# Pairwise feature-interaction tower with embedding look-ups and a final MLP

A Trainium2 kernel in raw Bass, and a series of changes to it. Each change is traced through the code, then its result is given.

The kernel scores 512 rows in four chunks of 128, each made of four blocks of 32 rows, and each block passes through seven pair tiles. The tensor engine selects pair sums, contracts them into x1, turns x1 and x, and contracts over D. ACT and DVE square, round to hi and lo parts, and copy PSUM results to SBUF, while GpSimd gathers embedding rows that one-hot matmuls against small tables do not supply. The look-ups, x turns and contractions share `g_bank` and `misc_bank`. Counting semaphores such as `xblk_done`, `g_act`, `g_dve` and `picked` order each write after the reads of the earlier contents.

## The inputs

The reference program's inputs, by name, type and shape:

~~~text
dense_ctx: float32 [512, 16]
ids: int32 [512, 39]
tbl_0: float32 [125000, 16]
tbl_1: float32 [12500, 16]
tbl_2: float32 [1250, 16]
tbl_3: float32 [1000, 16]
tbl_4: float32 [1250, 16]
tbl_5: float32 [1000, 16]
tbl_6: float32 [125000, 16]
tbl_7: float32 [1250, 16]
tbl_8: float32 [1250, 16]
tbl_9: float32 [125000, 16]
tbl_10: float32 [125000, 16]
tbl_11: float32 [12500, 16]
tbl_12: float32 [1250, 16]
tbl_13: float32 [125000, 16]
tbl_14: float32 [1000, 16]
tbl_15: float32 [125000, 16]
tbl_16: float32 [1250, 16]
tbl_17: float32 [1000, 16]
tbl_18: float32 [1250, 16]
tbl_19: float32 [1250, 16]
tbl_20: float32 [1000, 16]
tbl_21: float32 [1250, 16]
tbl_22: float32 [1000, 16]
tbl_23: float32 [125000, 16]
tbl_24: float32 [125000, 16]
tbl_25: float32 [1250, 16]
tbl_26: float32 [1250, 16]
tbl_27: float32 [125000, 16]
tbl_28: float32 [1000, 16]
tbl_29: float32 [125000, 16]
tbl_30: float32 [1250, 16]
tbl_31: float32 [1000, 16]
tbl_32: float32 [1250, 16]
tbl_33: float32 [1000, 16]
tbl_34: float32 [1250, 16]
tbl_35: float32 [125000, 16]
tbl_36: float32 [125000, 16]
tbl_37: float32 [1250, 16]
tbl_38: float32 [1250, 16]
W_top1: float32 [272, 512]
b_top1: float32 [512]
W_top2: float32 [512, 256]
b_top2: float32 [256]
W_top3: float32 [256, 1]
L0_rec_W0: float32 [1, 1521, 128]
L0_rec_W1: float32 [1, 4992, 128]
~~~

## The kernel

This version passes the check below. Parts that the changes do not touch are left out, as marked.

~~~python
from contextlib import ExitStack
import concourse.bass as bass
from concourse import mybir
F32 = mybir.dt.float32
BF16 = mybir.dt.bfloat16
F16 = mybir.dt.float16
F32R = mybir.dt.float32r
I32 = mybir.dt.int32
U8 = mybir.dt.uint8
ACT = mybir.ActivationFunctionType
ALU = mybir.AluOpType
B, M, D = 512, 39, 16
H = 128
CH = 128
NCH = B // CH
BB = 32
NB = CH // BB
GB = 8
NG = BB // GB
COLS = BB * D
P3 = 3 * M
PAIRS = M * (M + 1) // 2
NT = -(-PAIRS // 128)
FULL = NT - 1
LEFT = PAIRS - 128 * FULL
ROWS = [128] * FULL + [96]
DVE_ROUNDS = (1, 3, 5)
ACT_TO = [n - sum(m < n for m in DVE_ROUNDS) for n in range(NT + 1)]
DVE_TO = [n - ACT_TO[n] for n in range(NT + 1)]
LAG = 2
LAG1 = 4
CUTS = (0, 32, 39)
SEAMS = (1,)
SPLIT_AT = (4, 6)
TURNS = ((0, 5), (5, 11), (11, 16))
G_AT = 4
G_KEPT = 2
XT_AT = 4
SPREAD_AT = 5
MO = M + 1
QB = GB // 2
QC = MO * QB
HALF = D * QB
XBUFS = 3
K = NCH * NB
TILES = NT * K
RING = 4
RING2 = 8
HOT = 5
LATER = 4
DENSE, F1, F2 = 16, 512, 256
M1, M2 = F1 // 128, F2 // 128
SP = 125
VOCAB = [125000, 12500, 1250, 1000, 1250, 1000, 125000, 1250, 1250, 125000, 125000, 12500, 1250, 125000, 1000, 125000,
         1250, 1000, 1250, 1250, 1000, 1250, 1000, 125000, 125000, 1250, 1250, 125000, 1000, 125000, 1250, 1000, 1250,
         1000, 1250, 125000, 125000, 1250, 1250]
ORDER = [f for v in (1250, 1000) for f in range(M) if VOCAB[f] == v] + [f for f in range(M) if VOCAB[f] > 1250]
SETS = [(0, 8, 10), (8, 8, 10), (16, 9, 8)]
PAIRS_OF = [rows // 2 for _, _, rows in SETS]
E = 3 * 16
NS = 25
PARTS = (0, 3, 2, 2)
LATE_AT = (NT + 1, 2 * NT + 3)
IDS_HELD = 24
LOOK_AT = 4
SLOTS = LATER * sum(PARTS)
HEAD_SLOTS = 16
PIECES = ((0, 16), (16, NS), (NS, M))
ACT_FIELDS = 5
def build_tower(nc, ids, tables, pair_w_a, pair_w_b, touches, select, w1, w_top1, w_dense, w_top2, b_top2, w_top3,
                dense_t, ident_b, ident_f, own_row, ident_h, row_ids, small_tables, y):
    with ExitStack() as ctx:
        def sb(name, shape, dt=F32):
            return ctx.enter_context(nc.sbuf_tensor(name, shape, dt))
        def bank(name):
            return ctx.enter_context(nc.psum_tensor(name, [128, 512], F32))
        def sem(name):
            return ctx.enter_context(nc.semaphore(name))
        ids_sb = sb("ids_sb", [128, NCH * M], I32)
        pair_w_hi = sb("pair_w_hi", [128, NT, H], F32R)
        pair_w_lo = sb("pair_w_lo", [128, FULL, H], F32R)
        sel = sb("sel", [P3, NT, 128], BF16)
        odd = sb("odd", [128, NCH, NS], I32)
        later_ids = sb("later_ids", [SP, IDS_HELD, CH], F16)
        row_id = sb("row_id", [SP, len(SETS), max(PAIRS_OF)])
        tab_parts0 = sb("tab_parts0", [SP, 8, 10, 3, D], BF16)
        tab_parts1 = sb("tab_parts1", [SP, 8, 10, 3, D], BF16)
        half_h = sb("half_h", [128, NCH, NS], F16)
        eye_h = sb("eye_h", [128, 128], F16)
        later_hot = sb("later_hot", [SP, HOT, LATER, CH], BF16)
        later_low = sb("later_low", [128, LATER * max(PARTS) * D], I32)
        wt1 = sb("wt1", [128, 2, F1])
        wtd = sb("wtd", [128, F1])
        wt2 = sb("wt2", [128, M1, F2])
        bt2 = sb("bt2", [128, M2])
        wt3 = sb("wt3", [128, M2])
        dense_sb = sb("dense_sb", [128, B])
        dense_h1 = sb("dense_h1", [128, M1, B - CH])
        idb = sb("idb", [128, 128], BF16)
        idf = sb("idf", [128, 128])
        emb = sb("emb", [128, NCH * M * D])
        rest = sb("rest", [128, M * D])
        later_looked = rest[:, 0:LATER * max(PARTS) * E].rearrange("b (f q d) -> b f q d", q=3, d=D)
        parts = sb("parts", [128, D, 3, M], BF16)
        x3 = sb("x3", [P3, 2, NB * NG * 2, D, QB], BF16)
        own = sb("own", [128, QB])
        xblk = sb("xblk", [128, XBUFS, NG, QB, MO])
        with ExitStack() as early:
            def sb_early(name, shape, dt=F32):
                return early.enter_context(nc.sbuf_tensor(name, shape, dt))
            wa = sb_early("wa", [128, NT, H])
            wb = sb_early("wb", [128, NT, H])
            touch = sb_early("touch", [128, NT, M])
            half_i = sb_early("half_i", [128, NCH, NS], I32)
            looked = sb_early("looked", [128, NS, 3, D])
            low_word = sb_early("low_word", [128, NS * D], I32)
            tab = [sb_early(f"tab{n}", [SP, w, rows, D]) for n, (_, w, rows) in enumerate(SETS)]
            tab_parts = [tab_parts0, tab_parts1, sb_early("tab_parts2", [SP, *SETS[2][1:], 3, D], BF16)]
            onehot = [sb_early(f"onehot{n}", [SP, PAIRS_OF[n], SETS[n][1], CH], BF16) for n in range(len(SETS))]
            pair_w = sb_early("pair_w", [128, NT, H])
        prod = sb("prod", [128, RING, COLS])
        prod_hi = sb("prod_hi", [128, RING2, COLS], F32R)
        prod_lo = sb("prod_lo", [128, RING2, COLS], F32R)
        g_sb = sb("g_sb", [128, 2, MO, CH])
        x1h = sb("x1h", [H, COLS])
        x1_t = sb("x1_t", [128, NG * H])
        z2 = emb[:, 0:CH]
        h1 = emb[:, CH:CH + F1].rearrange("p (m b) -> p m b", m=M1)
        y_sb = emb[0:1, CH + F1:CH + F1 + B]
        h2 = dense_sb[:, 0:M2 * CH].rearrange("p (m b) -> p m b", m=M2)
        w1_sb = sb("w1_sb", [128, M, H])
        pair_bank = [bank("pair_bank0"), bank("pair_bank1")]
        turn_bank = bank("turn_bank")
        x1_banks = [bank("x1_bank0"), bank("x1_bank1")]
        g_bank = [bank("g_bank0"), bank("g_bank1")]
        misc_bank = bank("misc_bank")
# ... lines 137 to 164 left out
        mlp_in = sem("mlp_in")
        dense_in = sem("dense_in")
        dense_mm = sem("dense_mm")
        dense_dve = sem("dense_dve")
        dense_act = sem("dense_act")
        h1_sum = sem("h1_sum")
        gathered = [[sem(f"gathered{c}_{p}") for p in range(len(SPLIT_AT) if c else 1)] for c in range(NCH)]
        split_first_done = sem("split_first_done")
        split_left = sem("split_left")
        split_mid = sem("split_mid")
        split_done = sem("split_done")
        turned = sem("turned")
        x3_a = sem("x3_a")
# ... lines 178 to 210 left out
        y_out = sem("y_out")
        def wait(eng, s, value):
            if value > 0:
                eng.wait_ge(s, value)
        def upper(ap):
            return ap.bitcast(BF16).rearrange("p (n two) -> p n two", two=2)[:, :, 1]
        def by_d(ap):
            return ap.rearrange("p (i d) -> p d i", d=D)
        def low_bytes(ap):
            return ap.rearrange("p f r d -> p (f r d)").bitcast(U8).rearrange(
                "p (n d four) -> p n four d", d=D, four=4)[:, :, 0:2, :]
        def pieces(c):
            return len(PIECES) + c * len(SPLIT_AT)
        def wait_whole(eng, c, f1):
            if c == 0 or PARTS[c]:
                eng.wait_ge(words_done, lookups(c) if c or f1 == M else sum(f + w <= f1 for f, w, _ in SETS))
            if c:
                for p in range(len(SPLIT_AT)):
                    if CUTS[p + 1] <= f1:
                        eng.wait_ge(gathered[c][p], 16 * (CUTS[p + 1] - max(CUTS[p], first_gathered(c))))
            elif f1 == M:
                eng.wait_ge(gathered[0][0], gathers(0))
        def piece(c, f1):
            return pieces(c - 1) + CUTS.index(f1) if c else [end for _, end in PIECES].index(f1) + 1
        def piece_of(c, f):
            return [f < end for end in CUTS[1:]].index(True) if c else 0
        def rows_before(n):
            return sum(PAIRS_OF[:n])
        def halved(bank):
            return bank[0:SP, :].bitcast(F16)
        def bank_fields(n):
            w = SETS[n][1]
            m = -(-w // 2)
            return (look_bank[n][0], 0, m), (look_bank[n][1], m, w - m)
        def looked_rows(bank, fields, row):
            return bank[:, 0:fields * 2 * E].rearrange("b (f r e) -> b f r e", r=2, e=E)[:, :, row, :]
        def nth(c, part):
            return sum(PARTS[:c]) + part
        def picks(c, part):
            return len(SETS) + nth(c, part) + 1
        def first_gathered(c):
            return LATER * PARTS[c] if c else NS
        def look_step(c, part):
            return ((c - 1) * NB + part + (c > 1 and PARTS[c] < 3)) * NT + LOOK_AT
        def look_at(n):
            return [(c, part) for c in range(1, NCH) for part in range(PARTS[c]) if look_step(c, part) == n]
        def looks_ahead_of(n):
            return sum(look_step(c, part) < n for c in range(1, NCH) for part in range(PARTS[c]))
        def hot_at(n):
            return [(c, part, r) for c in range(1, NCH) for part in range(PARTS[c]) for r in range(HOT)
                    if max(look_step(c, part) - 6 + r, (c - 1) * NB * NT) == n]
        def later_cols(f):
            return g_bank[f // 2][:, f % 2 * 2 * E:(f % 2 + 1) * 2 * E]
        def later_rows(half, row):
            return looked_rows(g_bank[half], 2, row)
        def turned_x1(k):
            return x1_banks[0 if k == K - 1 else k % 2]
        def lookups(c):
            return len(SETS) + sum(parts > 0 for parts in PARTS[:c + 1])
        def gathers(c):
            return 16 * (M - first_gathered(c))
        def turn_banks(c):
            return (x1_banks[0], misc_bank, pair_bank[0]) if c else (turn_bank, misc_bank, pair_bank[0])
        def turned_x(c, part):
            d0, d1 = TURNS[part]
            return (x3[:, c % 2, :, d0:d1, :].rearrange("p g d b -> p d g b"),
                    turn_banks(c)[part][0:P3, 0:(d1 - d0) * CH // 2].bitcast(BF16).rearrange(
                        "p (d g b) -> p d g b", g=NB * NG * 2, b=QB))
        def ended(k):
            return (k + 1) % NB == 0 and (k + 1) // NB in SEAMS
        def block_rows(k):
            return x3[:, k // NB % 2, k % NB * NG * 2:(k % NB + 1) * NG * 2, :, :].rearrange("p g d b -> p (g d b)")
        def hi(n):
            return prod_hi[0:ROWS[n % NT], n % RING2, :]
        def lo(n):
            return prod_lo[:, n % RING2, :] if n % NT < FULL else prod_hi[32:64, n % RING2, :]
        def g_cols(k, pair, half):
            b0 = (k % NB) * BB + pair * 2 * GB
            return g_sb[:, k // NB % 2, :, b0:b0 + 2 * GB].rearrange("p i (g h b) -> p i g h b", g=2, b=QB)[:, :, :, half, :]
        def g_out(k, pair, half):
            if k == K - 1 and pair == 1:
                return (turned_x1(k) if half else misc_bank)[:, 0:2 * QC]
            if pair == 1 and not ended(k):
                return x1_banks[k % 2][:, 0:2 * QC] if half else misc_bank[:, QC:3 * QC]
            return g_bank[half][:, 0:2 * QC]
        def g_bank_cols(k, pair, half):
            return g_out(k, pair, half).rearrange("p (g b i) -> p i g b", g=2, b=QB)
        def x1_halves(k):
            return (slice(0, COLS // 2), slice(COLS // 2, COLS)) if k == K - 1 else (slice(0, COLS),)
# ... lines 300 to 336 left out
        def _(pool):
            pool.wait_ge(ids_in, 16)
            for c in range(NCH):
                for f in range(first_gathered(c), M):
                    at = (c * M + f) * D
                    pool.indirect_dma_start(
                        out=emb[:, at:at + D], out_offset=None, in_=tables[f],
                        in_offset=bass.IndirectOffsetOnAxis(ap=ids_sb[:, c * M + f:c * M + f + 1], axis=0),
                    ).then_inc(gathered[c][piece_of(c, f)], 16)
        @block.tensor
        def _(pe):
            def turn(c, part):
                pe.wait_ge(split_first_done, pieces(c))
                pe.wait_ge(split_mid, pieces(c))
                pe.wait_ge(split_done, pieces(c))
                kept = 2 * (c * NB - (1 if c in SEAMS else 2))
                if c and part == 0:
                    pe.wait_ge(g_dve, kept)
                if c and part == 1:
                    pe.wait_ge(g_act, kept)
                d0, d1 = TURNS[part]
                out = turn_banks(c)[part][0:P3, :].bitcast(BF16).rearrange("p (d b) -> p d b", b=CH)
# ... lines 359 to 361 left out
            def select_pair(n):
                k, t = divmod(n, NT)
                if n % (NT * NB) == 0:
                    pe.wait_ge(x3_a, 2 * (k // NB + 1))
                    pe.wait_ge(x3_b, k // NB + 1)
                wait(pe, sq_done, n - 1)
                pe.matmul(pair_bank[n % 2][0:ROWS[t], :], sel[:, t, 0:ROWS[t]], block_rows(k),
                          start=True, stop=True).then_inc(pair_sel, 1)
            def turn_x(k):
                wait(pe, xblk_done, k)
                pe.wait_ge(x3_b, k // NB + 1)
                wait(pe, g_act, 2 * (k - 1))
                for g in range(NG):
                    mm = pe.matmul(misc_bank[:, g * MO:g * MO + M], block_rows(k)[:, g * H:(g + 1) * H],
                                   sel[:, 0, 0:M], start=True, stop=True)
                mm.then_inc(xt_done, 1)
            def layer1(n):
                k, t = divmod(n, NT)
                pe.wait_ge(lo_done, n + 1)
                if t == 0:
                    wait(pe, x1_done, k - 1)
                    wait(pe, g_dve, 2 * (k - 1))
                    if k == 1:
                        pe.wait_ge(dense_act, 2)
                p = slice(0, ROWS[t])
                mm = pe.matmul(x1_banks[k % 2][:, :], pair_w_hi[p, t, :], hi(n), start=(t == 0), stop=(t == FULL))
                if t < FULL:
                    pe.matmul(x1_banks[k % 2][:, :], pair_w_hi[p, t, :], lo(n), start=False, stop=False)
                    mm = pe.matmul(x1_banks[k % 2][:, :], pair_w_lo[p, t, :], hi(n), start=False, stop=False)
                mm.then_inc(l1_done, 1)
            def turn_x1(k):
                pe.wait_ge(x1_kept, k + 1)
                if k == K - 1:
                    pe.wait_ge(g_dve, 2 * k)
                for g in range(NG):
                    if k == K - 1 and g == NG // 2:
                        pe.wait_ge(x1_kept, K + 1)
                    mm = pe.transpose(turned_x1(k)[:, g * H:(g + 1) * H], x1h[:, g * 128:(g + 1) * 128], idf[:, :])
                mm.then_inc(x1_turned, 1)
            def contract_d(k, pair):
                if k == 0 and pair == 0:
                    pe.wait_ge(dense_dve, 2)
                if pair == 0:
                    pe.wait_ge(x1_done, k + 1)
                    pe.wait_ge(xblk_done, k + 1 if ended(k) else min(k + 2, K))
                    pe.wait_ge(picked, len(SETS) + looks_ahead_of((k + (1 if ended(k) else 2)) * NT))
                    wait(pe, g_act, 2 * k)
                    wait(pe, g_dve, 2 * k)
                elif k == K - 1:
                    pe.wait_ge(x1_done, K + 1)
                elif ended(k):
                    pe.wait_ge(g_act, 2 * k + 1)
                    pe.wait_ge(g_dve, 2 * k + 1)
                for at in range(2):
                    g = 2 * pair + at
                    for half in range(2):
                        rows = slice(half * HALF, (half + 1) * HALF)
                        mm = pe.matmul(g_out(k, pair, half)[:, at * QC:(at + 1) * QC], x1_t[rows, g * H:(g + 1) * H],
                                       xblk[rows, k % XBUFS, g, :, :].rearrange("p b i -> p (b i)"), start=True, stop=True)
                mm.then_inc(g_mm, 1)
            def look_up_later(c, part):
                pe.wait_ge(picked, len(SETS) + nth(c, part))
                pe.wait_ge(dense_dve, 2)
                k = look_step(c, part) // NT
                kept = 2 * k if k and ended(k - 1) else 2 * (k - 1)
                wait(pe, g_act, kept)
                wait(pe, g_dve, kept)
                for r in range(HOT):
                    pe.wait_ge(later_hot_done, HOT * nth(c, part) + r + 1)
                    for f in range(LATER):
                        rows = tab_parts[part // 2][:, LATER * (part % 2) + f, 2 * r:2 * r + 2, :, :]
                        mm = pe.matmul(later_cols(f), later_hot[:, r, f, :],
                                       rows.rearrange("p r q d -> p (r q d)"), start=(r == 0 and f % 2 == 0),
                                       stop=(r == HOT - 1 and f % 2 == 1))
                    mm.then_inc(later_row, 1)
            def spread_later(q, bank):
                for s in range(8 * q, min(8 * q + 8, SLOTS)):
                    c = [s < LATER * sum(PARTS[:n + 1]) for n in range(NCH)].index(True)
                    f = s - LATER * sum(PARTS[:c])
                    mm = pe.transpose(halved(bank)[:, s % 8 * CH:(s % 8 + 1) * CH],
                                      half_h[:, c, f:f + 1].to_broadcast([128, SP]), eye_h[:, :])
                mm.then_inc(later_spread, 1)
            def layer2(c, i0, i1):
                if i0 == 0:
                    pe.wait_ge(g_act, 2 * NB * (c + 1))
                    pe.wait_ge(g_dve, 2 * NB * (c + 1))
                    wait(pe, y_kept, c)
                for i in range(i0, i1):
                    mm = pe.matmul(turn_bank[:, 0:CH], w1_sb[:, i, :], g_sb[:, c % 2, i, :], start=(i == 0), stop=(i == M - 1))
                if i1 == M:
                    mm.then_inc(z2_mm, 1)
            def columns(banks, m):
                return banks[m][:, m * CH:(m + 1) * CH]
            def h1_part(c, m, part, last=False):
                cols = slice(m * 128, (m + 1) * 128)
                w, rows = ((wtd[:, cols], dense_sb[:, c * CH:(c + 1) * CH]), (wt1[:, 0, cols], g_sb[:, c % 2, M, :]),
                           (wt1[:, 1, cols], z2[:, :]))[part]
                return pe.matmul(columns(h1_banks[last], m), w, rows, start=(part == (not last)), stop=(part == 2))
            def dense_part(m):
                pe.matmul(dense_bank[m][:, 0:B - CH], wtd[:, m * 128:(m + 1) * 128], dense_sb[:, 0:B - CH], start=True,
                          stop=True).then_inc(dense_mm, 1)
            def mlp1(c):
                pe.wait_ge(z2_done, c + 1)
                for m in range(M1):
                    for part in (1, 2):
                        mm = h1_part(c, m, part)
                    mm.then_inc(h1_mm, 1)
            def last_mlp1():
                for m in range(M1):
                    h1_part(NCH - 1, m, 1, True)
                pe.wait_ge(z2_done, NCH)
                for m in range(M1):
                    h1_part(NCH - 1, m, 2, True).then_inc(h1_mm, 1)
# ... lines 475 to 484 left out
            def mlp3(c, last=False):
                if not last:
                    pe.wait_ge(h2_done, M2 * (c + 1))
                for q in range(M2):
                    if last:
                        pe.wait_ge(h2_done, M2 * c + q + 1)
                    mm = pe.matmul(y_bank[last][0:1, 0:CH], wt3[:, q:q + 1], h2[:, q, :], start=(q == 0),
                                   stop=(q == M2 - 1))
                mm.then_inc(y_mm, 1)
            def seam(c):
# ... lines 495 to 502 left out
                turn(c, 0)
                pe.wait_ge(xblk_done, k)
                turn(c, 1)
                pe.wait_ge(sq_done, n - 1)
                turn(c, 2)
                contract_d(k - 1, 1)
                select_pair(n)
                select_pair(n + 1)
                layer2(c - 1, 0, 4)
                select_pair(n + 2)
                layer2(c - 1, 4, 8)
                select_pair(n + 3)
                layer2(c - 1, 8, 13)
            def step(n):
                c, j, t = n // (NT * NB), n // NT % NB, n % NT
                m = n - LAG1
                k, u = divmod(m, NT)
                if c in SEAMS and j == 0 and t < LAG1:
                    if t == 0:
                        seam(c)
                    return
                late = 1 <= c < NCH and j == 0
                if late and t == 0:
                    layer1(m)
                    layer1(m + 1)
                    pe.wait_ge(x1_done, n // NT - 1)
                    turn(c, 0)
                    pe.wait_ge(xblk_done, n // NT)
                    turn(c, 1)
                    pe.wait_ge(sq_done, n - 1)
                    turn(c, 2)
                    layer1(m + 2)
                if n < TILES:
                    select_pair(n)
                if m >= 0 and (not late or t >= LAG1):
                    layer1(m)
                if late and t == 1:
                    layer1(m + 2)
                if t == XT_AT and n < TILES:
                    turn_x(n // NT)
                for part in look_at(n):
                    look_up_later(*part)
                if u == 0 and k >= 1 and not ended(k - 1):
                    turn_x1(k - 1)
                if u == G_AT and k >= 1 and not ended(k - 1):
                    contract_d(k - 1, 0)
                    contract_d(k - 1, 1)
                if n >= TILES:
                    return
                if n in LATE_AT:
                    pe.wait_ge(dense_act, 2)
                    pe.wait_ge(later_ids_ok, HEAD_SLOTS // 8 + LATE_AT.index(n))
                    spread_later(HEAD_SLOTS // 8 + LATE_AT.index(n), turn_bank)
                if c in SEAMS and 13 + 3 * (NT * j + t - LAG1) < M:
                    layer2(c - 1, 13 + 3 * (NT * j + t - LAG1), min(16 + 3 * (NT * j + t - LAG1), M))
                if j == 2 and c >= 1 and c not in SEAMS:
                    layer2(c - 1, 3 * t, 3 * t + 3)
                if j == 3 and c >= 1 and t < 6 and c not in SEAMS:
                    layer2(c - 1, 21 + 3 * t, 24 + 3 * t)
                if j == 0 and c >= 2 and t == 2:
                    mlp1(c - 2)
                if j == 0 and c >= 2 and t == 6:
                    mlp2(c - 2)
                if j == 1 and c >= 2 and t == 3:
                    mlp3(c - 2)
# ... lines 568 to 577 left out
            for n in range(len(SETS)):
                pe.wait_ge(tab_hi, n + 1)
                pe.wait_ge(tab_low, n + 1)
                if n == 1:
                    pe.wait_ge(later_ids_ok, 1)
                if n == 2:
                    pe.wait_ge(tab_low_rest, 1)
# ... lines 585 to 642 left out
        def _(dve):
# ... lines 644 to 672 left out
            def keep_low_rest():
                dve.wait_ge(tab_in[2], 32)
                dve.tensor_copy(tab_parts[2][:, ACT_FIELDS:, :, 1:3, :].rearrange("p f r q d -> p (f r) q d"),
                                low_bytes(tab[2][:, ACT_FIELDS:, :, :])).then_inc(tab_low_rest, 1)
            def pick(n):
                dve.wait_ge(odd_ok, 1)
                dve.wait_ge(looked_ok, n + 1)
                for bank, first, fields in bank_fields(n):
                    f0 = SETS[n][0] + first
                    last = dve.copy_predicated(looked[:, f0:f0 + fields, :, :].rearrange("b f q d -> b f (q d)"),
                                               odd[:, 0, f0:f0 + fields].unsqueeze(2).to_broadcast([128, fields, E]),
                                               looked_rows(bank, fields, 1))
                last.then_inc(picked, 1)
            def pick_later(c, part):
                dve.wait_ge(looked_ok, picks(c, part))
                for half in range(2):
                    f0 = LATER * part + 2 * half
                    last = dve.copy_predicated(later_looked[:, f0:f0 + 2, :, :].rearrange("b f q d -> b f (q d)"),
                                               odd[:, c, f0:f0 + 2].unsqueeze(2).to_broadcast([128, 2, E]),
                                               later_rows(half, 1))
                last.then_inc(picked, 1)
            def words(n, c=0):
                f0, w = (0, LATER * PARTS[c]) if c else SETS[n][:2]
                done = lookups(c) if c else n + 1
                dve.wait_ge(picked, picks(c, PARTS[c] - 1) if c else n + 1)
                low, words_in = (later_low[:, 0:w * D], later_looked[:, 0:w, :, :]) if c else (
                    low_word[:, f0 * D:(f0 + w) * D], looked[:, f0:f0 + w, :, :])
                dve.scalar_tensor_tensor(low.rearrange("b (f d) -> b f d", d=D), words_in[:, :, 2, :], 256.0,
                                         words_in[:, :, 1, :], ALU.mult, ALU.add).then_inc(low_ok, 1)
                dve.wait_ge(low_ok, done)
                at = (c * M + f0) * D
                dve.tensor_tensor(emb[:, at:at + w * D].bitcast(I32).rearrange("b (f d) -> b f d", d=D),
                                  words_in[:, :, 0, :].bitcast(I32), low.rearrange("b (f d) -> b f d", d=D),
                                  ALU.bitwise_or).then_inc(words_done, 1)
            def keep_turned(c):
                for part in (0, 2):
                    dve.wait_ge(turned, len(TURNS) * c + part + 1)
                    dve.tensor_copy(*turned_x(c, part)).then_inc(x3_a, 1)
            def later_one_hot(c, part, r):
                at = HOT * nth(c, part) + r
                dve.wait_ge(later_ids_ok, LATER * nth(c, part) // 8 + 1)
                s = LATER * nth(c, part) % IDS_HELD
                wait(dve, later_row, at + 1 - HOT)
                dve.tensor_scalar(later_hot[:, r, :, :].rearrange("p w b -> p (w b)"),
                                  later_ids[:, s:s + LATER, :].rearrange("p w b -> p (w b)"),
                                  row_id[:, 0, r:r + 1], None, ALU.is_equal).then_inc(later_hot_done, 1)
            def round_hi(n):
                k, t = divmod(n, NT)
                dve.wait_ge(sq_done, n + 1)
                wait(dve, l1_done, n + 1 - RING2)
                dve.tensor_copy(hi(n), prod[0:ROWS[t], n % RING, :]).then_inc(hi_dve, 1)
            def take_lo(n):
                k, t = divmod(n, NT)
                if t in DVE_ROUNDS:
                    dve.wait_ge(hi_dve, len(DVE_ROUNDS) * k + DVE_TO[t + 1])
                else:
                    dve.wait_ge(hi_act, (NT - len(DVE_ROUNDS)) * k + ACT_TO[t + 1])
                wait(dve, l1_done, n + 1 - RING2)
                rows = slice(0, 128) if t < FULL else slice(32, 64)
                dve.tensor_tensor(lo(n), prod[rows, n % RING, :], prod_hi[rows, n % RING2, :],
                                  ALU.subtract).then_inc(lo_done, 1)
            def tile(n):
                if n < TILES + 1 and (n - 1) % NT in DVE_ROUNDS:
                    round_hi(n - 1)
                if LAG <= n < TILES + LAG and not (n % (NT * NB) == 0 and NT * NB <= n < TILES or n % (NT * NB) == 1 and NT * NB <= n < TILES):
                    take_lo(n - LAG)
            def spread_x(k):
                dve.wait_ge(xt_done, k + 1)
                wait(dve, g_mm, 2 * (k - XBUFS + 1))
                x_turned = misc_bank[:, 0:NG * MO].rearrange("p (g i) -> p g i", g=NG)[:, :, 0:M]
                dve.tensor_tensor(xblk[:, k % XBUFS, :, :, 0:M], x_turned.unsqueeze(2).to_broadcast([128, NG, QB, M]),
                                  own[:, :].unsqueeze(1).unsqueeze(3).to_broadcast([128, NG, QB, M]),
                                  ALU.mult).then_inc(xblk_done, 1)
            def keep_g(k, pair):
                dve.wait_ge(g_mm, 2 * k + pair + 1)
                dve.tensor_copy(g_cols(k, pair, 1), g_bank_cols(k, pair, 1)).then_inc(g_dve, 1)
            def relu1(c, last=False):
                if last:
                    for m in range(M1):
                        dve.wait_ge(h1_mm, M1 * c + m + 1)
                        dve.tensor_scalar(h1[:, m, :], h1_banks[1][m][:, m * CH:(m + 1) * CH], 0.0, None,
                                          ALU.max).then_inc(h1_done, 1)
                    return
                dve.wait_ge(dense_act, 2)
                dve.wait_ge(dense_dve, 2)
                dve.wait_ge(h1_mm, M1 * (c + 1))
                dve.tensor_tensor(h1[:, :, :], turn_bank[:, :].rearrange("p (m b) -> p m b", m=M1),
                                  dense_h1[:, :, c * CH:(c + 1) * CH], ALU.add).then_inc(h1_sum, 1)
                dve.wait_ge(h1_sum, c + 1)
                dve.tensor_scalar(h1[:, :, :], h1[:, :, :], 0.0, None, ALU.max).then_inc(h1_done, M1)
            def step(n):
                c, j, t = n // (NT * NB), n // NT % NB, n % NT
                k = n // NT
                splits = j == 3 and c + 1 < NCH
                looks = PARTS[c + 1] if c + 1 < NCH else 0
                seam = c in SEAMS and j == 0
                if c >= 1 and j == 0 and t == 0:
                    keep_turned(c)
                    if seam:
                        keep_g(k - 1, 1)
                    else:
                        take_lo(n - 1)
                tile(n)
                for part in look_at(n - 1):
                    pick_later(*part)
                if t == G_KEPT and k >= 2 and not ended(k - 1) and not ended(k - 2):
                    keep_g(k - 2, 0)
                    keep_g(k - 2, 1)
                if j == 0 and c >= 2 and t == 4:
                    relu1(c - 2)
                if t == SPREAD_AT:
                    spread_x(k)
                for part in hot_at(n):
                    later_one_hot(*part)
                if look_at(n - 2) and look_at(n - 2)[0][1] == looks - 1:
                    words(0, c + 1)
                for p in range(len(SPLIT_AT) - 1):
                    if splits and t == SPLIT_AT[p]:
                        split_rest(c + 1, CUTS[p], CUTS[p + 1])
                    if splits and t == SPLIT_AT[p] + 1:
                        split_lo(c + 1, CUTS[p], CUTS[p + 1])
                if splits and t == NT - 1:
                    take_lo(n - 1)
                    if c + 1 in SEAMS:
                        take_lo(n)
                        keep_g(k - 1, 0)
                        keep_g(k - 1, 1)
                    split_rest(c + 1, *CUTS[-2:])
                    split_lo(c + 1, *CUTS[-2:])
                    if c + 1 in SEAMS:
                        keep_g(k, 0)
            def keep_dense(m):
                dve.wait_ge(dense_mm, m + 1)
                dve.tensor_copy(dense_h1[:, m, :], dense_bank[m][:, 0:B - CH]).then_inc(dense_dve, 1)
# ... lines 807 to 853 left out
        def _(act):
            def keep_turned(c):
                act.wait_ge(turned, len(TURNS) * c + 2)
                act.activation(*turned_x(c, 1), ACT.Copy).then_inc(x3_b, 1)
            def split_first(c, f0=0, f1=M):
                wait_whole(act, c, f1)
                wait(act, turned, len(TURNS) * c)
                act.activation(parts[:, :, 0, f0:f1],
                               by_d(upper(emb[:, c * M * D + f0 * D:c * M * D + f1 * D])), ACT.Copy).then_inc(split_first_done, 1)
            def split_second(c, f0=0, f1=M):
                act.wait_ge(split_left, piece(c, f1))
                wait(act, turned, len(TURNS) * c)
                act.activation(parts[:, :, 1, f0:f1],
                               by_d(upper(rest[:, f0 * D:f1 * D])), ACT.Copy).then_inc(split_mid, 1)
            def square(n):
                t = n % NT
                act.wait_ge(pair_sel, n + 1)
                wait(act, lo_done, n + 1 - RING)
                act.activation(prod[0:ROWS[t], n % RING, :], pair_bank[n % 2][0:ROWS[t], :], ACT.Square).then_inc(sq_done, 1)
            def round_hi(n):
                act.wait_ge(sq_done, n + 1)
                wait(act, l1_done, n + 1 - RING2)
                act.activation(hi(n), prod[0:ROWS[n % NT], n % RING, :], ACT.Copy).then_inc(hi_act, 1)
            def tile(n):
                if n == 1:
                    round_hi(0)
                if n < TILES:
                    square(n)
                if n >= 2 and (n - 1) % NT not in DVE_ROUNDS and not (n % (NT * NB) == 0 and n < TILES):
                    round_hi(n - 1)
            def keep_x1h(k):
                act.wait_ge(l1_done, NT * (k + 1))
                wait(act, x1_turned, k)
                for cols in x1_halves(k):
                    act.activation(x1h[:, cols], x1_banks[k % 2][:, cols], ACT.Copy).then_inc(x1_kept, 1)
            def keep_x1(k):
                act.wait_ge(x1_turned, k + 1)
                wait(act, g_mm, 2 * k)
                for cols in x1_halves(k):
                    act.activation(x1_t[:, cols], turned_x1(k)[:, cols], ACT.Copy).then_inc(x1_done, 1)
            def keep_g(k, pair):
                act.wait_ge(g_mm, 2 * k + pair + 1)
                act.activation(g_cols(k, pair, 0), g_bank_cols(k, pair, 0), ACT.Copy).then_inc(g_act, 1)
            def keep_z2(c):
                act.wait_ge(z2_mm, c + 1)
                act.activation(z2[:, :], turn_bank[:, 0:CH], ACT.Copy).then_inc(z2_done, 1)
            def relu2(c, last=False):
                for m in range(M2):
                    act.wait_ge(h2_mm, M2 * c + (m + 1 if last else M2))
                    act.activation(h2[:, m, :], h2_banks[last][m][:, m * CH:(m + 1) * CH], ACT.Relu,
                                   bias=bt2[:, m:m + 1]).then_inc(h2_done, 1)
            def keep_y(c, last=False):
                act.wait_ge(y_mm, c + 1)
                act.activation(y_sb[:, c * CH:(c + 1) * CH], y_bank[last][0:1, 0:CH], ACT.Copy).then_inc(y_kept, 1)
            def keep_later_ids(q, bank):
                act.wait_ge(later_spread, q + 1)
                s0, s1 = 8 * q, min(8 * q + 8, SLOTS)
                if s1 > IDS_HELD:
                    act.wait_ge(later_hot_done, HOT * PARTS[1])
                    s0, s1 = s0 - IDS_HELD, s1 - IDS_HELD
                act.activation(later_ids[:, s0:s1, :].rearrange("p w b -> p (w b)"), halved(bank)[:, 0:(s1 - s0) * CH],
                               ACT.Copy).then_inc(later_ids_ok, 1)
            def step(n):
                c, j, t = n // (NT * NB), n // NT % NB, n % NT
                k = n // NT
                splits = j == 3 and c + 1 < NCH
                if t == 0 and j == 0 and c >= 2:
                    keep_z2(c - 2)
                if c >= 1 and j == 0 and t == 0:
                    keep_turned(c)
                    if c in SEAMS:
                        keep_g(k - 1, 1)
                for part in look_at(n - 1):
                    keep_looked_later(*part)
                if t == 3 and k >= 1 and not ended(k - 1):
                    square(n)
                    keep_x1h(k - 1)
                    round_hi(n - 1)
                else:
                    tile(n)
                if t == G_KEPT and k >= 2 and not ended(k - 1) and not ended(k - 2):
                    keep_g(k - 2, 0)
                    keep_g(k - 2, 1)
                if t == 5 and k >= 1 and not ended(k - 1):
                    keep_x1(k - 1)
                if t == 1 and j == 1 and c >= 2:
                    relu2(c - 2)
                if t == 4 and j == 1 and c >= 2:
                    keep_y(c - 2)
                if n - 1 in LATE_AT:
                    keep_later_ids(HEAD_SLOTS // 8 + LATE_AT.index(n - 1), turn_bank)
                for p in range(len(SPLIT_AT) - 1):
                    if splits and t == SPLIT_AT[p]:
                        split_first(c + 1, CUTS[p], CUTS[p + 1])
                    if splits and t == SPLIT_AT[p] + 1:
                        split_second(c + 1, CUTS[p], CUTS[p + 1])
                if splits and t == NT - 1:
                    if c + 1 in SEAMS:
                        round_hi(n)
                        keep_g(k - 1, 0)
                        keep_g(k - 1, 1)
                        keep_x1h(k)
                        keep_x1(k)
                    split_first(c + 1, *CUTS[-2:])
                    split_second(c + 1, *CUTS[-2:])
                    if c + 1 in SEAMS:
                        keep_g(k, 0)
                    else:
                        round_hi(n)
            def keep_dense(m):
                act.wait_ge(dense_mm, m + 1)
                act.activation(dense_h1[:, m, :], dense_bank[m][:, 0:B - CH], ACT.Copy).then_inc(dense_act, 1)
            def keep_table(n):
                act.wait_ge(tab_in[n], 32)
# ... lines 968 to 977 left out
                    f0 = SETS[n][0] + first
                    last = act.activation(looked[:, f0:f0 + fields, :, :].rearrange("b f q d -> b f (q d)"),
                                          looked_rows(bank, fields, 0), ACT.Copy)
                last.then_inc(looked_ok, 1)
            def keep_looked_later(c, part):
                act.wait_ge(later_row, HOT * (nth(c, part) + 1))
                act.wait_ge(split_done, pieces(c - 1))
                for half in range(2):
                    f0 = LATER * part + 2 * half
                    last = act.activation(later_looked[:, f0:f0 + 2, :, :].rearrange("b f q d -> b f (q d)"),
                                          later_rows(half, 0), ACT.Copy)
                last.then_inc(looked_ok, 1)
            for q in range(HEAD_SLOTS // 8):
# ... lines 991 to 1000 left out
            act.wait_ge(pair_w_done, 1)
            act.activation(pair_w_hi[:, :, :], pair_w[:, :, :], ACT.Copy, scale=0.5).then_inc(pair_w_split, 1)
            keep_turned(0)
            for n in range(LAG1):
# ... lines 1005 to 1026 left out
def kernel(**inputs):
# ... lines 1028 to 1033 left out
    def give(name, a):
        arrays[name] = np.ascontiguousarray(a)
        args.append(nc.dram_tensor(name, arrays[name].shape, mybir.dt.from_np(arrays[name].dtype),
                                   kind="ExternalInput").ap())
        return args.pop()
# ... lines 1039 to 1081 left out
    own_row = give("own_row", np.tile(np.eye(QB, dtype=np.float32), (128 // QB, 1)))
    y = nc.dram_tensor("y", (1, B), F32, kind="ExternalOutput").ap()
# ... lines 1084 to 1088 left out
~~~

## The check

Each version is built for the chip and then run in the instruction-level simulator with its race detector on. The run must end, and the outputs must be finite and agree with the reference within bounds. A version can fail by a data race (a PSUM bank conflict among them), a semaphore race, a deadlock, NaN or inf, wrong values, a read of memory that it has not written, or a refusal by the build. The simulator fills memory that was never written with NaN and refuses most reads of bytes that still belong to an earlier tile.

## Change 1, to the kernel above

~~~diff
--- before.py
+++ after.py
@@ -35,8 +35,8 @@
 TURNS = ((0, 5), (5, 11), (11, 16))
 G_AT = 4
 G_KEPT = 2
-XT_AT = 4
-SPREAD_AT = 5
+XT_AT = 3
+SPREAD_AT = 4
 MO = M + 1
 QB = GB // 2
 QC = MO * QB
@@ -60,8 +60,7 @@
 E = 3 * 16
 NS = 25
 PARTS = (0, 3, 2, 2)
-LATE_AT = (NT + 1, 2 * NT + 3)
-IDS_HELD = 24
+LATE_AT = (NT + 1, NT + 3)
 LOOK_AT = 4
 SLOTS = LATER * sum(PARTS)
 HEAD_SLOTS = 16
@@ -81,7 +80,7 @@
         pair_w_lo = sb("pair_w_lo", [128, FULL, H], F32R)
         sel = sb("sel", [P3, NT, 128], BF16)
         odd = sb("odd", [128, NCH, NS], I32)
-        later_ids = sb("later_ids", [SP, IDS_HELD, CH], F16)
+        later_ids = sb("later_ids", [SP, SLOTS, CH], F16)
         row_id = sb("row_id", [SP, len(SETS), max(PAIRS_OF)])
         tab_parts0 = sb("tab_parts0", [SP, 8, 10, 3, D], BF16)
         tab_parts1 = sb("tab_parts1", [SP, 8, 10, 3, D], BF16)
@@ -225,7 +224,7 @@
             if c == 0 or PARTS[c]:
                 eng.wait_ge(words_done, lookups(c) if c or f1 == M else sum(f + w <= f1 for f, w, _ in SETS))
             if c:
-                for p in range(len(SPLIT_AT)):
+                for p in range(len(CUTS) - 1):
                     if CUTS[p + 1] <= f1:
                         eng.wait_ge(gathered[c][p], 16 * (CUTS[p + 1] - max(CUTS[p], first_gathered(c))))
             elif f1 == M:
@@ -404,7 +403,7 @@
                 if pair == 0:
                     pe.wait_ge(x1_done, k + 1)
                     pe.wait_ge(xblk_done, k + 1 if ended(k) else min(k + 2, K))
-                    pe.wait_ge(picked, len(SETS) + looks_ahead_of((k + (1 if ended(k) else 2)) * NT))
+                    pe.wait_ge(picked, len(SETS) + looks_ahead_of((k + 2) * NT))
                     wait(pe, g_act, 2 * k)
                     wait(pe, g_dve, 2 * k)
                 elif k == K - 1:
@@ -422,10 +421,8 @@
             def look_up_later(c, part):
                 pe.wait_ge(picked, len(SETS) + nth(c, part))
                 pe.wait_ge(dense_dve, 2)
-                k = look_step(c, part) // NT
-                kept = 2 * k if k and ended(k - 1) else 2 * (k - 1)
-                wait(pe, g_act, kept)
-                wait(pe, g_dve, kept)
+                wait(pe, g_act, 2 * (look_step(c, part) // NT - 1))
+                wait(pe, g_dve, 2 * (look_step(c, part) // NT - 1))
                 for r in range(HOT):
                     pe.wait_ge(later_hot_done, HOT * nth(c, part) + r + 1)
                     for f in range(LATER):
@@ -508,6 +505,7 @@
                 contract_d(k - 1, 1)
                 select_pair(n)
                 select_pair(n + 1)
+                turn_x(k)
                 layer2(c - 1, 0, 4)
                 select_pair(n + 2)
                 layer2(c - 1, 4, 8)
@@ -540,8 +538,6 @@
                     layer1(m + 2)
                 if t == XT_AT and n < TILES:
                     turn_x(n // NT)
-                for part in look_at(n):
-                    look_up_later(*part)
                 if u == 0 and k >= 1 and not ended(k - 1):
                     turn_x1(k - 1)
                 if u == G_AT and k >= 1 and not ended(k - 1):
@@ -553,6 +549,8 @@
                     pe.wait_ge(dense_act, 2)
                     pe.wait_ge(later_ids_ok, HEAD_SLOTS // 8 + LATE_AT.index(n))
                     spread_later(HEAD_SLOTS // 8 + LATE_AT.index(n), turn_bank)
+                for part in look_at(n):
+                    look_up_later(*part)
                 if c in SEAMS and 13 + 3 * (NT * j + t - LAG1) < M:
                     layer2(c - 1, 13 + 3 * (NT * j + t - LAG1), min(16 + 3 * (NT * j + t - LAG1), M))
                 if j == 2 and c >= 1 and c not in SEAMS:
@@ -710,8 +708,8 @@
                     dve.tensor_copy(*turned_x(c, part)).then_inc(x3_a, 1)
             def later_one_hot(c, part, r):
                 at = HOT * nth(c, part) + r
-                dve.wait_ge(later_ids_ok, LATER * nth(c, part) // 8 + 1)
-                s = LATER * nth(c, part) % IDS_HELD
+                s = LATER * nth(c, part)
+                dve.wait_ge(later_ids_ok, s // 8 + 1)
                 wait(dve, later_row, at + 1 - HOT)
                 dve.tensor_scalar(later_hot[:, r, :, :].rearrange("p w b -> p (w b)"),
                                   later_ids[:, s:s + LATER, :].rearrange("p w b -> p (w b)"),
@@ -908,9 +906,6 @@
             def keep_later_ids(q, bank):
                 act.wait_ge(later_spread, q + 1)
                 s0, s1 = 8 * q, min(8 * q + 8, SLOTS)
-                if s1 > IDS_HELD:
-                    act.wait_ge(later_hot_done, HOT * PARTS[1])
-                    s0, s1 = s0 - IDS_HELD, s1 - IDS_HELD
                 act.activation(later_ids[:, s0:s1, :].rearrange("p w b -> p (w b)"), halved(bank)[:, 0:(s1 - s0) * CH],
                                ACT.Copy).then_inc(later_ids_ok, 1)
             def step(n):
@@ -925,12 +920,9 @@
                         keep_g(k - 1, 1)
                 for part in look_at(n - 1):
                     keep_looked_later(*part)
+                tile(n)
                 if t == 3 and k >= 1 and not ended(k - 1):
-                    square(n)
                     keep_x1h(k - 1)
-                    round_hi(n - 1)
-                else:
-                    tile(n)
                 if t == G_KEPT and k >= 2 and not ended(k - 1) and not ended(k - 2):
                     keep_g(k - 2, 0)
                     keep_g(k - 2, 1)
~~~

The change moves turn_x, spread_x and look_up_later to other points in their steps, adds turn_x(k) to seam, gives later_ids all SLOTS, and rewrites several waits. Two things are to be checked: whether turn_x runs once per block and writes misc_bank only after its earlier contents are read, and whether contract_d and look_up_later each write g_bank only after the other's results are read.

`XT_AT` is now 3. `step` calls `turn_x(n // NT)` at t = 3, but in block 4 it returns for every t below `LAG1`, 4, so the one call in `seam`, with k = 4, takes its place. That makes sixteen calls, and `spread_x(k)` waits for `xt_done` of k + 1. Each call first waits for `xblk_done` of k, which ends `spread_x(k - 1)`; for `x3_b`, which ends the copy of `turn(c, 1)`; and for `g_act` of 2 * (k - 1), which ends ACT's copies of `contract_d(k - 2, 1)`. `misc_bank` has been read by then.

Look-ups fall at t = 4 of blocks 0, 1, 2, 5, 6, 9 and 10. In block b they wait for `g_act` and `g_dve` of 2 * (b - 1), the copies of `contract_d(b - 2)`; block 5's count of 8 covers both pairs of `contract_d(3)`. In turn, `contract_d(k)` waits for `picked` of 3 plus the look-ups below step 7 * (k + 2). At the seam three lie below 35, the same as below 28, all issued. `pick_later` waits for `looked_ok` first, so ACT's read and DVE's have both ended.

Verdict: it passes the check.

Result: the version passed the check.

## Change 2, to the kernel above

~~~diff
--- before.py
+++ after.py
@@ -404,7 +404,7 @@
                 if pair == 0:
                     pe.wait_ge(x1_done, k + 1)
                     pe.wait_ge(xblk_done, k + 1 if ended(k) else min(k + 2, K))
-                    pe.wait_ge(picked, len(SETS) + looks_ahead_of((k + (1 if ended(k) else 2)) * NT))
+                    pe.wait_ge(picked, len(SETS) + looks_ahead_of((k + 2) * NT))
                     wait(pe, g_act, 2 * k)
                     wait(pe, g_dve, 2 * k)
                 elif k == K - 1:
@@ -508,6 +508,7 @@
                 contract_d(k - 1, 1)
                 select_pair(n)
                 select_pair(n + 1)
+                turn_x(k)
                 layer2(c - 1, 0, 4)
                 select_pair(n + 2)
                 layer2(c - 1, 4, 8)
~~~

The change makes contract_d's picked wait count look-ups before block k + 2 for every block, and adds a turn_x(k) call to seam. Two things are to be checked: whether the picked count awaited at a seam is reached by look-ups already issued, and whether turn_x runs once per block, so that xt_done matches the count spread_x awaits and misc_bank is stable while read.

At the seam `contract_d` runs with k = 3. The look-ups stand at steps 4, 11, 18, 39, 46, 67 and 74. Three lie below 4 * 7 = 28 and the same three below 5 * 7 = 35, so the awaited `picked` is 6 in either form. The seam is step 28; all three were issued before it, and each `pick_later` comes one step after its look-up. That wait is reached.

`XT_AT` is still 4. `seam` runs with k = 4 and calls `turn_x(4)`, raising `xt_done` to 5. `step` returns early in block 4 only for t below `LAG1`, 4, so step 32 calls `turn_x(4)` again. Its waits, `xblk_done` of 4, `x3_b` of 2 and `g_act` of 6, were met by the first call. `spread_x(4)` waits for `xt_done` of 5 and `g_mm` of 4, so DVE may read `misc_bank` while the second call writes it. The Trainium skill, "PSUM — Partial Sum Buffer", says such a pair collides. `xt_done` also runs one ahead, so it no longer orders `spread_x(5)` after `turn_x(5)`.

Verdict: it fails with a data race.

Result: the version failed with a data race.

~~~text
PsumBankConflict: PSUM bank conflict (core 0): DVE READ(misc_bank) and the earlier PE WRITE(misc_bank) both use PSUM bank 7, partitions 0-31, and nothing orders them: the earlier instruction is PE instruction #476 and engine DVE is only synchronized with PE instructions through #463. Two engines may not access one 2048-byte PSUM bank within the same 32-partition quadrant at the same time, reads included and whether or not their bytes overlap (here partitions 0-127 on PE and 0-127 on DVE): the bank is one single-ported RAM per partition and the hardware does not arbitrate. On trn2 the NEFF runs to completion and NRT reports TRAINIUM_NC_ERROR_TYPE_PSUM_COLLISION (NRT_EXEC_COMPLETED_WITH_ERR, code 1004), a colliding read can return corrupted data and a colliding Activation or DVE write is mostly dropped; measured for every pairing of a PE write, an Activation read or write and a DVE read or write in one block, clean across quadrants and across banks. Order the two with a semaphore wait, or put them on different banks. (neuron-cc's scheduler fences such pairs, in a pass concourse does not run; Tile serializes the accesses to each PSUM bank.)
[cut]
~~~

## Change 3, to the kernel above

~~~diff
--- before.py
+++ after.py
@@ -59,8 +59,8 @@
 PAIRS_OF = [rows // 2 for _, _, rows in SETS]
 E = 3 * 16
 NS = 25
-PARTS = (0, 3, 2, 2)
-LATE_AT = (NT + 1, 2 * NT + 3)
+PARTS = (0, 3, 3, 3)
+LATE_AT = (NT + 1, 2 * NT + 3, 2 * NT + 5)
 IDS_HELD = 24
 LOOK_AT = 4
 SLOTS = LATER * sum(PARTS)
@@ -168,7 +168,7 @@
         dense_dve = sem("dense_dve")
         dense_act = sem("dense_act")
         h1_sum = sem("h1_sum")
-        gathered = [[sem(f"gathered{c}_{p}") for p in range(len(SPLIT_AT) if c else 1)] for c in range(NCH)]
+        gathered = [[sem(f"gathered{c}_{p}") for p in range(len(CUTS) - 1 if c else 1)] for c in range(NCH)]
         split_first_done = sem("split_first_done")
         split_left = sem("split_left")
         split_mid = sem("split_mid")
@@ -220,12 +220,12 @@
             return ap.rearrange("p f r d -> p (f r d)").bitcast(U8).rearrange(
                 "p (n d four) -> p n four d", d=D, four=4)[:, :, 0:2, :]
         def pieces(c):
-            return len(PIECES) + c * len(SPLIT_AT)
+            return len(PIECES) + c * (len(CUTS) - 1)
         def wait_whole(eng, c, f1):
             if c == 0 or PARTS[c]:
                 eng.wait_ge(words_done, lookups(c) if c or f1 == M else sum(f + w <= f1 for f, w, _ in SETS))
             if c:
-                for p in range(len(SPLIT_AT)):
+                for p in range(len(CUTS) - 1):
                     if CUTS[p + 1] <= f1:
                         eng.wait_ge(gathered[c][p], 16 * (CUTS[p + 1] - max(CUTS[p], first_gathered(c))))
             elif f1 == M:
~~~

The change raises PARTS to three look-ups for each later chunk, adds a third LATE_AT step, and derives piece counts from CUTS instead of SPLIT_AT. Two things are to be checked: whether keep_later_ids overwrites a later_ids slot only after every later_one_hot using its old ids, and whether look-ups in a chunk's first block write g_bank and later_looked only after earlier contents are read.

Nine look-ups of `LATER` = 4 fields use ids 0 to 35, and `later_ids` holds 24. Chunk 1 uses slots 0 to 11, chunk 2 slots 12 to 23, chunk 3 slots 0 to 11 again. `keep_later_ids(3)` writes slots 0 to 7 and `keep_later_ids(4)` slots 8 to 11. Both wait for `later_hot_done` of `HOT * PARTS[1]` = 15, all one-hots of chunk 1, the last issued at DVE step 16; the copies come at ACT steps 18 and 20. Chunk 3's one-hots wait for `later_ids_ok` of 4, 4 and 5. No id in use is overwritten.

Chunks 2 and 3 now begin at steps 32 and 60, in blocks 4 and 8. In block 4 `ended(k - 1)` holds and `kept` is 8, both pairs of `contract_d(3)`; in block 8 it is 14, through `contract_d(6)` of step 57. `picked` of 6 and 9 ends the earlier look-ups. The seam's `contract_d` awaits the three look-ups below 28, all issued. `later_looked` lies in `rest`: `keep_looked_later` waits for `split_done` of 5 and 7, and ACT's earlier `split_first` waited for `words_done` of 4 and 5. `len(CUTS) - 1` equals `len(SPLIT_AT)`, 2.

Verdict: it passes the check.

Result: the version passed the check.
